# A change to a kernel

A Trainium2 kernel in raw Bass. Each change is traced through the code before it is run; then its result is given, and at the end why.

## The inputs

From the reference program:

~~~python
kernel_name = 'mk_sandwich_d1_jaxref_r4_bc5a52'
~~~

The reference program's inputs, by name, type and shape:

~~~text
L0_attn_x: float32 [8, 512, 512]
L0_attn_Wq: float32 [512, 512]
L0_attn_bq: float32 [512]
L0_attn_Wk: float32 [128, 512]
L0_attn_bk: float32 [128]
L0_attn_Wv: float32 [128, 512]
L0_attn_bv: float32 [128]
L0_attn_Wo: float32 [512, 512]
L0_attn_bo: float32 [512]
L0_ffn_wa: float32 [512, 16]
L0_ffn_rg: float32 [16, 512, 256]
L0_ffn_rgb: float32 [16, 256]
L0_ffn_rw1: float32 [16, 512, 256]
L0_ffn_rb1: float32 [16, 256]
L0_ffn_rw2: float32 [16, 256, 512]
L0_ffn_rb2: float32 [16, 512]
L0_ffn_sg: float32 [2, 512, 256]
L0_ffn_sgb: float32 [2, 256]
L0_ffn_sw1: float32 [2, 512, 256]
L0_ffn_sb1: float32 [2, 256]
L0_ffn_sw2: float32 [2, 256, 512]
L0_ffn_sb2: float32 [2, 512]
~~~

## The kernel

This version passes the check below. Parts that the changes do not touch are left out, as marked.

~~~python
import numpy as np
import concourse.bass as bass
from concourse import mybir
from contextlib import ExitStack
from itertools import islice, zip_longest
F32 = mybir.dt.float32
F32R = mybir.dt.float32r
BF16 = mybir.dt.bfloat16
I32 = mybir.dt.int32
ALU = mybir.AluOpType
ACT = mybir.ActivationFunctionType
AX = mybir.AxisListType
B, T, D = 8, 512, 512
NQ, NKV, HD, GROUP = 16, 4, 32, 4
E, F, SH = 16, 256, 2
NT = B * T // 128
NS = 2 * NT + E - 1
NSLOT = 7
XW = 516
EPS = 1e-5
SCALE = float(HD) ** -0.5
NP = 8
SPLIT = ((0, 0), (0, 1), (1, 0))
class Once:
    def __init__(self, e):
        self.e, self.seen = e, {}
    def wait_ge(self, sem, value):
        if value > self.seen.get(id(sem), 0):
            self.seen[id(sem)] = value
            self.e.wait_ge(sem, value)
class Tally:
    def __init__(self, sem):
        self.sem, self.n = sem, 0
    def up(self, by=1):
        self.n += by
        return by
def interleave(*threads):
    live = [[g, w, 0.0] for g, w in threads]
    while live:
        for t in list(live):
            t[2] += t[1]
            while t[2] >= 1.0:
                t[2] -= 1.0
                try:
                    next(t[0])
                except StopIteration:
                    live.remove(t)
                    break
class Banks:
    def __init__(self, first, n):
        self.first, self.n, self.at = first, n, -1
        self.busy, self.had = [False] * n, [None] * n
    def take(self, step):
        self.at += 1
        while self.busy[self.at % self.n]:
            assert not all(self.busy)
            self.at += 1
        i = self.at % self.n
        before, self.had[i], self.busy[i] = self.had[i], step, True
        return self.first + i, before
    def done(self, bank):
        self.busy[bank - self.first] = False
class Plan:
    def __init__(self):
        self.steps, self.nth, self.counts = [], {}, {}
        self.bank, self.before, self.slot, self.slot_before = {}, {}, {}, {}
    def add(self, *step):
        self.steps.append(step)
        n = self.counts[step[0]] = self.counts.get(step[0], 0) + 1
        self.nth[step] = n
        return step
    def on(self, banks, step, name=None):
        self.bank[step], self.before[step] = banks.take(name or step)
        return self.bank[step]
MAX_TILES = (*((g, h, n, i) for g in range(2) for h, n, i in ((0, 4, 0), (0, 2, 1), (2, 2, 1))),
             *((g, h, 1, i) for g in range(2) for i in (2, 3) for h in range(4)))
NMAX = len(MAX_TILES)
MAX_OF = (14, NMAX)
def score_tiles(qh, kc):
    if kc == 2 * qh + 1:
        return ((0, 0, 4, 128), (1, 0, 4, 128))
    return ((0, 0, 2, 256), (0, 2, 2, 256), (1, 0, 2, 256), (1, 2, 2, 256))
def on_diagonal(qh, kc):
    return kc >= 2 * qh
def plan_attention():
    P = Plan()
    G, M, U, PS = Banks(0, 3), Banks(3, 2), Banks(5, 1), Banks(0, NP)
    def chain(*gens):
        for g in gens:
            yield from g
    def wait(n):
        for _ in range(n):
            yield
    def beside(*gens):
        for _ in zip_longest(*gens):
            yield
    def claim(*step, name=None):
        while all(G.busy):
            yield
        P.add(*step)
        P.on(G, step, name)
    def freed(*step):
        G.done(P.bank[step])
# ... lines 104 to 163 left out
    def move(b, c, qh):
        P.add("qmove", b, c, qh)
        yield
    def maxima(b, p):
        def turn(g):
            while all(M.busy):
                yield
            s = P.add("maxT", b, g)
            P.on(M, s)
            yield
            P.add("mTcp", b, g)
            M.done(P.bank[s])
# ... lines 176 to 195 left out
        def values(qh, kc, slots):
            s = P.add("pv", b, p, qh, kc)
            for i in slots:
                PS.done(i)
                PS.had[i] = s
            if kc == 2 * qh + 1:
                P.add("yev", b, p, qh)
# ... lines 203 to 293 left out
    def rest():
        for j in range(5):
            P.add("late", j)
            yield
    def early():
        for x_ in range(SH):
            P.add("wload", x_)
            yield
            for j in range(6):
                P.add("wsplit", x_, j)
                yield
                yield
    def zeros(b):
        for n in range(NS * b // (B - 1), NS * (b + 1) // (B - 1)):
            P.add("zero", n)
            yield
# ... lines 310 to 314 left out
    H = 27
# ... lines 316 to 342 left out
def plan_moe():
    P = Plan()
    GU, TR, OU = Banks(0, 3), Banks(3, 2), Banks(5, 3)
    N = SH * NT
    def router():
        s = P.add("route", 0)
        P.on(GU, s, "rank")
        P.bank["count"], P.before["count"] = GU.take("count")
        yield
        P.add("route", 1)
        GU.done(P.bank[s])
        GU.done(P.bank["count"])
        yield
        for j in range(2, 14):
            P.add("route", j)
            yield
    def shared():
        for n in range(N + 2):
            if n < N:
                s = P.add("up", n)
                GU.done(P.on(GU, s))
            if 0 <= n - 1 < N:
                s = P.add("turn", n - 1)
                TR.done(P.on(TR, s))
            if 0 <= n - 2 < N:
                m = n - 2
                if m % SH == 0:
                    s = P.add("cT", m // SH)
                    TR.done(P.on(TR, s))
                    P.on(OU, ("down", m), ("out", m // SH))
                else:
                    P.bank["down", m] = P.bank["down", m - 1]
                P.add("down", m)
                if m % SH == SH - 1:
                    OU.done(P.bank["down", m])
            yield
    def spread():
        for t in range(NT):
            while ("down", SH * t + SH - 1) not in P.nth or ("route", 8) not in P.nth:
                yield
            P.add("spread", t)
            yield
    route = router()
    next(route)
    interleave((route, 1), (shared(), 1), (spread(), 1))
    for j in range(-1, NS + 2):
        if j + 1 < NS:
            s = P.add("take", j + 1)
            TR.done(P.on(TR, s))
        if 0 <= j < NS:
            s = P.add("rup", j)
            GU.done(P.on(GU, s))
        if 0 <= j - 1 < NS:
            s = P.add("rturn", j - 1)
            TR.done(P.on(TR, s))
        if 0 <= j - 2 < NS:
            s = P.add("rdown", j - 2)
            OU.done(P.on(OU, s))
    return P
def program(nc, x, wq, bq, wk, bk, wv, bv, wo, bo, wa, w1, b1, w2, b2, rb, trig, trigk, sel, out):
    XT = nc.dram_tensor("xt_scratch", [NT, 128, 1024], F32, kind="Internal").ap()
    XN = nc.dram_tensor("xn_scratch", [NT, 128, D], F32, kind="Internal").ap()
    X1 = nc.dram_tensor("x1_scratch", [NT, 128, D], F32, kind="Internal").ap()
    XS = nc.dram_tensor("xs_scratch", [NS * 128, XW], F32, kind="Internal").ap()
    YT = nc.dram_tensor("yt_scratch", [2 * NT * 128 + NS * 128, D], F32, kind="Internal").ap()
    x_t = x.rearrange("b (i p) d -> (b i) p d", p=128)
    out_t = out.rearrange("b (i p) d -> (b i) p d", p=128)
    PA, PM = plan_attention(), plan_moe()
    ctx = ExitStack()
    with ctx:
        def sem(name):
            return ctx.enter_context(nc.semaphore(name))
        def sems(name, n):
            return [sem(f"{name}{i}") for i in range(n)]
        bank = [ctx.enter_context(nc.psum_tensor(f"bank{i}", [128, 512], F32)) for i in range(8)]
        oh = ctx.enter_context(nc.sbuf_tensor("oh", [128, 2, NT, E], BF16))
        pw = ctx.enter_context(nc.sbuf_tensor("pw", [128, 2, NT], F32))
        iw = ctx.enter_context(nc.sbuf_tensor("iw", [128, 4, E], F32))
        ident = ctx.enter_context(nc.sbuf_tensor("ident", [128, 128], F32))
        ones = ctx.enter_context(nc.sbuf_tensor("ones", [2, 128], F32R))
        mhalf = ctx.enter_context(nc.sbuf_tensor("mhalf", [128, 4], F32))
        def here():
            return -(-nc.sbuf_base // 32) * 32
# ... lines 426 to 430 left out
        dve_own = sem("dve_own")
        pool_own = sem("pool_own")
# ... lines 433 to 452 left out
        with actx:
            def sb(name, shape, dt=F32):
                return actx.enter_context(nc.sbuf_tensor(name, shape, dt))
# ... lines 456 to 511 left out
            wst = nc.alloc_sbuf_tensor_at("wst", [128, 3072], F32, offset=low)
# ... lines 513 to 515 left out
        with fctx:
            def sb2(name, shape, dt=F32):
                return fctx.enter_context(nc.sbuf_tensor(name, shape, dt))
            assert here() == low
            sb2("taken", [128, 5 * 3072])
            wr = sb2("wr", [128, 3, 3072])
            ring = nc.alloc_sbuf_tensor_at("ring", [128, NSLOT, 3072], F32, offset=low + 12288)
            acc = sb2("acc", [128, NT, 512])
            comb = sb2("comb", [128, NT, E])
            bs = sb2("bs", [2, SH, 1024], F32R)
            rb_s = sb2("rb_s", [48, 512], F32R)
# ... lines 527 to 544 left out
            idx = sb2("idx", [128, 4], I32)
            upper = sb2("upper", [128, 128], BF16)
            one_b = sb2("one_b", [128, 128], BF16)
            bst3 = sb2("bst3", [128, 2, 6])
            mv3 = sb2("mv3", [128, 2, 2])
            ve3 = sb2("ve3", [128, 2])
            rs3 = sb2("rs3", [128, 2])
        NF = 4
        cmb2 = wr[:, 2, 0:NT * E].rearrange("p (t e) -> p t e", e=E)
        xr3 = xs[:, :, :, :].rearrange("p a b c -> p (a b) c")
        yo = wst[:, 0:1536].rearrange("p (a b) -> p a b", a=3)
        zx = wr[:, :, :].rearrange("p a b -> p (a b)")[:, 0:NF * 3 * 512].rearrange("p (s k d) -> p s k d", s=NF, k=3)
        YT_t = YT[0:2 * NT * 128, :].rearrange("(k i p) d -> k i p d", k=2, p=128)
        comb_dve, wd_pool, m_dve, up_pool = sem("comb_dve"), sem("wd_pool"), sem("m_dve"), sem("up_pool")
        rank_pe, cnt_pe, rank_dve, route_dve = sem("rank_pe"), sem("cnt_pe"), sem("rank_dve"), sem("route_dve")
        io_pool = sem("io_pool")
        d_b, b_act, b_dve = sem("d_b"), sem("b_act"), sem("b_dve")
        d_xt, d_xs, d_sc = sems("d_xt", 2), sems("d_xs", 2), sems("d_sc", 2)
        up_pe, gl_act, h_dve = sem("up_pe"), sem("gl_act"), sem("h_dve")
        turn_pe, hT_hi, hT_lo = sem("turn_pe"), sem("hT_hi"), sem("hT_lo")
        cT_pe, cT_act, down_pe, acc_dve, row_dve = sem("cT_pe"), sem("cT_act"), sem("down_pe"), sem("acc_dve"), sem("row_dve")
        d_wr, d_xr2, d_ys = sems("d_wr", 8), sems("d_xr2", 4), sems("d_ys", 3)
        take_pe, xg_act, idx_dve, ohj_dve = sem("take_pe"), sem("xg_act"), sem("idx_dve"), sem("ohj_dve")
        rup_pe, rgl_act, rh_dve = sem("rup_pe"), sem("rgl_act"), sem("rh_dve")
        rturn_pe, hr_act, rdown_pe, yo_dve = sem("rturn_pe"), sem("hr_act"), sem("rdown_pe"), sem("yo_dve")
        d_zy, d_zx = sems("d_zy", NF), sems("d_zx", NF)
        d_o = sems("d_o", NF)
        f_pool, f_mean, f_rs, f_out = sem("f_pool"), sem("f_mean"), sem("f_rs"), sem("f_out")
        read_by = {"xT": (xT_lo, "xTlo"), "max": (max_dve, "max"), "maxT": (mT_act, "mTcp"), "rb": (yn_dve, "ynm"),
                   "wo": (x1_dve, "x1"), "xnT": (xt_lo, "xtlo"), "rt": (lg_act, "lg"), "lgT": (af_act, "af"), "s": (s_exp, "s")}
        def bank_free(w, step):
            was = PA.before[step]
            if was is None:
                return
            if was[0] == "v":
                w.wait_ge(v_act, was[1] + 1)
            elif was[0] == "k":
                w.wait_ge(rope_in, 5 * was[1] + 1)
            elif was[0] == "qh":
                w.wait_ge(rope_in, 5 * was[1] + 2 + 2 * was[2] + was[3])
            else:
                sem_, reader = read_by[was[0]]
                w.wait_ge(sem_, PA.nth[(reader, *(was[1:3] if was[0] == "wo" else was[1:]))])
        moe_read_by = {"up": h_dve, "turn": hT_lo, "cT": cT_act, "out": acc_dve, "take": xg_act, "rup": rh_dve,
                       "rturn": hr_act, "rdown": yo_dve}
        def moe_bank_free(w, step):
            was = PM.before[step]
            if was is None:
                return
            if was in ("rank", "count"):
                w.wait_ge(rank_dve, 2)
            elif was[0] == "out":
                w.wait_ge(acc_dve, was[1] + 1)
            else:
                w.wait_ge(moe_read_by[was[0]], PM.nth[was])
        def resources(b, i):
            if b == B - 1 and i % 2:
                return 1, i // 2, xrb, x1b, xnb, xt2b, bst5, mv5, nb5, rs5
            return 0, 4 * b + (i if b < B - 1 else i // 2), xr0, x10, xn0, xt20, bst2, mv2, nb2, rs2
        def tile_before(b, i):
            if b == B - 1:
                return (b, i - 2) if i >= 2 else (b - 1, 3) if i == 0 else None
            return (b, i - 1) if i else (b - 1, 3) if b else None
        def nth(kind, key):
            return PA.nth[(kind, *key)]
        SPLITS = {"wv": (1, 1), "wk": (2, 2), "wq": (3, 3), "bv": (6, 4), "wo": (7, 5), "wa": (8, 6), "bo": (11, 7), "sel": (12, 7)}
        def q_moved(w, n, c):
            w.wait_ge(d_q[c][0], 96 * n)
            w.wait_ge(d_q[c][1], 96 * n)
        def first_region_free(w):
            w.wait_ge(q_pe, 4 * B)
            w.wait_ge(st_lo, 3 * B)
            for c in range(2):
                q_moved(w, B, c)
            w.wait_ge(d_k[0], 96 * (B // 2))
            w.wait_ge(d_k[1], 96 * (B // 2))
        def attention_over(w):
            w.wait_ge(rt_pe, NT)
            w.wait_ge(af_act, NT)
            w.wait_ge(ch_dve, 3 * B)
            w.wait_ge(rs2_, NT)
            w.wait_ge(w_dve, 6 * SH)
            w.wait_ge(d_zf, 16 * (NS - 1))
            for R, n in ((0, NT - 2), (1, 2)):
                w.wait_ge(d_s1[R], 16 * n)
                w.wait_ge(d_s2[R], 16 * n)
                w.wait_ge(d_s3[R], 16 * n)
        def row_table(j):
            return j % 4, j % 2, j % 3
# ... lines 634 to 642 left out
        def queries(ap, qh, kc):
            v = ap.rearrange("p (h q) -> p h q", h=2)
            return v[:, :, 128:256] if kc == 2 * qh + 1 else v
        def values_of(b, p, qh):
            return yT[:, b % 2, 2 * p:2 * p + 2, 256 * qh:256 * qh + 256]
        def pvs(b, p):
            return 12 * b + 6 * p + 6
        def pwb(n):
            return pw[:, n, :].rearrange("p (t o) -> p t o", o=1).to_broadcast([128, NT, E])
        def bc(a):
            return a.to_broadcast([128, 4, E])
        block = ctx.enter_context(nc.Block())
        @block.sync
        def _(e):
# ... lines 657 to 667 left out
            def fetch_x(b, i):
                R, n, xr = resources(b, i)[:3]
                if tile_before(b, i):
                    w.wait_ge(x1_dve, nth("x1", tile_before(b, i)))
                elif R:
                    first_region_free(w)
                else:
                    w.wait_ge(act_ld, SPLITS["bo"][0])
                e.dma_start(xr[:, :], x_t[4 * b + i]).then_inc(d_xr[R], 16)
            for step in PA.steps:
# ... lines 678 to 700 left out
                elif kind == "mTcp":
                    b, g = a
                    G = 4 * b + g
# ... lines 704 to 740 left out
                elif kind == "wload":
# ... lines 742 to 746 left out
                    e.dma_start(wst[:, 0:2048], w1[x_]).then_inc(d_w, 16)
                    e.dma_start(wst[:, 2048:3072], w2[x_]).then_inc(d_w, 16)
            attention_over(w)
            bw = wst[0:2, 0:1024]
# ... lines 751 to 755 left out
            w.wait_ge(b_act, 3 * SH)
            e.dma_start(wst[0:48, 0:512], rb).then_inc(d_b, 16)
            e.dma_start(b2r[:, :], b2[SH:SH + E, 0, :]).then_inc(d_b, 16)
            def load(t):
                if t < NT:
                    if t >= 2:
                        w.wait_ge(up_pe, SH * (t - 1))
                    e.dma_start(xt[:, t % 2, :].bitcast(F32), XT[t]).then_inc(d_xt[t % 2], 16)
            def load_rows(t):
                if t < NT:
                    s = t % 2
                    if t >= 2:
                        w.wait_ge(d_sc[s], 32 * (t // 2))
                        w.wait_ge(acc_dve, t - 1)
                    for n in range(2):
                        e.dma_start(xs[:, s, n, 0:512], XN[t]).then_inc(d_xs[s], 16)
            load(0)
            load(1)
            load_rows(0)
            load_rows(1)
            def fetch_rows(j):
                if j < NS:
                    s = j % 4
                    if j < 4:
                        w.wait_ge(down_pe, SH * NT)
                        w.wait_ge(acc_dve, NT)
                        w.wait_ge(d_sc[0], 16 * NT)
                        w.wait_ge(d_sc[1], 16 * NT)
                    else:
                        w.wait_ge(take_pe, j - 3)
                        w.wait_ge(idx_dve, j - 3)
                    e.dma_start(xr3[:, s, :], XS[128 * j:128 * j + 128, :]).then_inc(d_xr2[s], 16)
            def fetch_w(j):
                if j < NS:
                    w.wait_ge(route_dve, 9)
                    if j >= NSLOT:
                        w.wait_ge(rdown_pe, j - NSLOT + 1)
                    elif j >= 3:
                        w.wait_ge(down_pe, SH * NT)
                    ex = e.value_load(tab[0:1, 0, j:j + 1], min_val=0, max_val=E - 1)
                    sl = e.value_load(tab[0:1, 1, j:j + 1], min_val=0, max_val=NSLOT - 1)
                    fl = e.value_load(tab[0:1, 2, j:j + 1], min_val=0, max_val=1)
                    e.dma_start(ring[:, bass.ds(sl, 1), 0:2048], w1[bass.ds(ex + SH, 1)], cond=fl).then_inc(d_wr[j % 8], 16)
                    e.dma_start(ring[:, bass.ds(sl, 1), 2048:3072], w2[bass.ds(ex + SH, 1)], cond=fl).then_inc(d_wr[j % 8], 16)
            started = False
            for step in PM.steps:
                kind, n = step
                if kind == "up" and n % SH == SH - 1:
                    load(n // SH + 2)
                elif kind == "spread":
                    load_rows(n + 2)
                elif kind == "take":
                    if not started:
                        started = True
                        for j in range(NSLOT):
                            if j < 4:
                                fetch_rows(j)
                            fetch_w(j)
                    fetch_rows(n + 4)
                elif kind == "rdown":
                    fetch_w(n + NSLOT)
            def routed_over():
                w.wait_ge(rdown_pe, NS)
                w.wait_ge(yo_dve, NS)
                for i in range(8):
                    w.wait_ge(d_wr[i], 32 * len(range(i, NS, 8)))
            def fetch(t):
                if t < NT:
                    s = t % NF
                    if t < NF:
                        routed_over()
                    else:
                        w.wait_ge(f_out, t - NF + 1)
                    e.dma_start(zx[:, s, 2, :], X1[t]).then_inc(d_zx[s], 16)
                    for i in range(3):
                        w.wait_ge(d_ys[i], 16 * len(range(i, NS, 3)))
                    for k in range(2):
                        e.dma_start(zx[:, s, k, :], YT_t[k, t]).then_inc(d_zy[s], 16)
            for t in range(NF):
                fetch(t)
            for t in range(NT):
                w.wait_ge(f_out, t + 1)
                e.dma_start(out_t[t], acc[:, t, :]).then_inc(d_o[t % NF], 16)
                fetch(t + NF)
            for s in range(NF):
                e.wait_ge(d_o[s], 16 * (NT // NF))
        @block.scalar
        def _(e):
            w = Once(e)
            def split_hi(name):
                n, dst = wload_of[name]
                w.wait_ge(ld[n], 16)
                e.activation(dst(0), staged[name], ACT.Copy).then_inc(act_ld, 1)
            def bias(dst, a_, q, n, load, before, minus):
                row = rc[0:2, 0, 0:n]
                w.wait_ge(load, 16)
                if before:
                    w.wait_ge(act_ld, before)
                e.activation(row, a_, ACT.Copy).then_inc(act_ld, 1)
                w.wait_ge(dve_ld, minus)
                e.activation(dst[0:2, :], q, ACT.Copy).then_inc(act_ld, 1)
                w.wait_ge(act_ld, before + 2 if before else 5)
                e.activation(dst[0:1, :], row[0:1, :], ACT.Copy).then_inc(act_ld, 1)
# ... lines 859 to 861 left out
            for step in PA.steps:
# ... lines 863 to 895 left out
                elif kind == "mTcp":
                    b, g = a
                    G = 4 * b + g
# ... lines 899 to 1011 left out
            for step in PM.steps:
# ... lines 1013 to 1028 left out
                elif kind == "take":
# ... lines 1030 to 1033 left out
                    else:
                        w.wait_ge(up_pe, SH * NT)
                    e.activation(xg[:, q, 0:512], bank[PM.bank[step]][:, :], ACT.Copy).then_inc(xg_act, 1)
                elif kind == "rup":
                    q = n % 2
                    w.wait_ge(rup_pe, n + 1)
                    w.wait_ge(h_dve, SH * NT)
                    if n >= 2:
                        w.wait_ge(rh_dve, n - 1)
                    e.activation(gl[:, q, :], bank[PM.bank[step]][:, 0:256], ACT.Gelu).then_inc(rgl_act, 1)
                elif kind == "rturn":
                    q = n % 2
                    w.wait_ge(rturn_pe, n + 1)
                    if n >= 2:
                        w.wait_ge(rdown_pe, n - 1)
                    else:
                        w.wait_ge(down_pe, SH * NT)
                    e.activation(hr[:, q, 0, :], bank[PM.bank[step]][:, 0:256], ACT.Copy).then_inc(hr_act, 1)
        @block.vector
        def _(e):
            w = Once(e)
            chain = Tally(dve_own)
            def split_lo(name, hi):
                dst = wload_of[name][1]
                w.wait_ge(act_ld, hi)
                e.tensor_tensor(dst(1), staged[name], dst(0), ALU.subtract).then_inc(dve_ld, 1)
            split_lo("wv", 1)
            split_lo("wk", 2)
            split_lo("wq", 3)
            w.wait_ge(act_ld, 4)
            e.tensor_tensor(bv_q, bv_a, rc[0:2, 0, 0:128], ALU.subtract).then_inc(dve_ld, 1)
            e.memset(ones[:, :].bitcast(F32), 1.0).then_inc(dve_const, 1)
            e.memset(ov[:, :, :], 0.0).then_inc(dve_const, 1)
# ... lines 1067 to 1069 left out
            def rope_first(pa, ra, ba, tab_, n, waits_for):
                for j in range(2):
                    i = e.scalar_tensor_tensor(rp[0:n, j, :], pa[ra, :], ba, tab_[ra, j, :], ALU.add, ALU.mult)
                    i.then_inc(chain.sem if waits_for is None or j == 0 else rope_in, 1)
                    if waits_for is None or j == 0:
                        chain.up()
# ... lines 1076 to 1093 left out
            for step in PA.steps:
# ... lines 1095 to 1132 left out
                elif kind in ("max", "maxdo"):
# ... lines 1134 to 1139 left out
                    G = 4 * b + 2 * p + g_
# ... lines 1141 to 1259 left out
            def done():
                w.wait_ge(dve_own, chain.n)
# ... lines 1262 to 1285 left out
            def scan(n, st_, size, src, dst):
                done()
                e.tensor_tensor(dst[:, n:size], src[:, n:size], src[:, 0:size - n], ALU.add).then_inc(dve_own, chain.up())
                e.tensor_copy(dst[:, 0:n], src[:, 0:n]).then_inc(dve_own, chain.up())
# ... lines 1290 to 1375 left out
            for step in PM.steps:
# ... lines 1377 to 1379 left out
                elif kind == "up":
                    w.wait_ge(gl_act, n + 1)
                    if n >= 2:
                        w.wait_ge(turn_pe, n - 1)
                    e.tensor_tensor(hb[:, n % 2, :], bank[PM.bank[step]][:, 256:512], gl[:, n % 2, :], ALU.mult).then_inc(h_dve, 1)
                elif kind == "turn":
                    w.wait_ge(hT_hi, n + 1)
                    e.tensor_tensor(hT[:, n % 2, 1, :], bank[PM.bank[step]][:, 0:256], hT[:, n % 2, 0, :], ALU.subtract).then_inc(hT_lo, 1)
                elif kind == "down" and n % SH == SH - 1:
                    t, s = n // SH, (n // SH) % 2
                    w.wait_ge(down_pe, n + 1)
                    w.wait_ge(d_xs[s], 32 * (t // 2 + 1))
                    e.tensor_tensor(acc[:, t, :], bank[PM.bank[step]][:, :], xs[:, s, 0, 0:512], ALU.add).then_inc(acc_dve, 1)
                    w.wait_ge(wd_pool, 2)
                    w.wait_ge(dve_own, 1)
                    for k in range(2):
                        e.tensor_copy(xs[:, s, k, 512:514], wd[:, k, t, :]).then_inc(row_dve, 1)
                elif kind == "take":
                    s, q, _ = row_table(n)
                    w.wait_ge(d_xr2[s], 16 * (n // 4 + 1))
                    if n >= 4:
                        w.wait_ge(yo_dve, n - 3)
                        w.wait_ge(d_ys[(n - 4) % 3], 16 * ((n - 4) // 3 + 1))
                    e.tensor_copy(wcol[:, s:s + 1], xr3[:, s, 512:513]).then_inc(dve_own, chain.up())
                    w.wait_ge(wd_pool, 2)
                    e.tensor_scalar(pcol[:, s:s + 1], xr3[:, s, 513:514], 0.0, own[:, n:n + 1],
                                    ALU.is_equal, ALU.mult).then_inc(dve_own, chain.up())
                    done()
                    e.scalar_tensor_tensor(idx[:, s:s + 1], xr3[:, s, 513:514], -1.0, pcol[:, s:s + 1], ALU.add, ALU.add).then_inc(idx_dve, 1)
                    w.wait_ge(route_dve, 5)
                    if n >= 2:
# ... lines 1411 to 1413 left out
                elif kind == "rup":
                    q = n % 2
                    w.wait_ge(rgl_act, n + 1)
                    if n >= 2:
                        w.wait_ge(rturn_pe, n - 1)
                    e.tensor_tensor(hb[:, q, :], bank[PM.bank[step]][:, 256:512], gl[:, q, :], ALU.mult).then_inc(rh_dve, 1)
                elif kind == "rdown":
                    s, q, o = row_table(n)
                    w.wait_ge(rdown_pe, n + 1)
                    if n >= 3:
                        w.wait_ge(d_ys[o], 16 * (n // 3))
                    e.tensor_scalar(yo[:, o, :], bank[PM.bank[step]][:, :], wcol[:, s:s + 1], None, ALU.mult).then_inc(yo_dve, 1)
            for t in range(NT):
                s, q, a = t % NF, t % 2, acc[:, t, :]
                w.wait_ge(f_pool, t + 1)
                e.tensor_tensor(a, a, zx[:, s, 1, :], ALU.add).then_inc(dve_own, chain.up())
                done()
                e.bn_stats(bst3[:, q, :], a).then_inc(dve_own, chain.up())
                done()
                e.bn_aggr(mv3[:, q, :], bst3[:, q, :]).then_inc(dve_own, chain.up())
                done()
                if t >= 2:
                    w.wait_ge(f_rs, t - 1)
                e.tensor_scalar(ve3[:, q:q + 1], mv3[:, q, 1:2], EPS, None, ALU.add).then_inc(f_mean, 1)
                w.wait_ge(f_rs, t + 1)
                e.tensor_scalar(a, a, mv3[:, q, 0:1], rs3[:, q:q + 1], ALU.subtract, ALU.mult).then_inc(dve_own, chain.up())
                done()
                w.wait_ge(d_zx[s], 16 * (t // NF + 1))
                e.tensor_tensor(a, a, zx[:, s, 2, :], ALU.add).then_inc(f_out, 1)
        @block.gpsimd
        def _(e):
            w = Once(e)
# ... lines 1446 to 1448 left out
            e.affine_select(out=ident[:, :], in_=ident[:, :], compare_op=ALU.not_equal, fill=1.0, base=0, pattern=[[-1, 128]],
                            channel_multiplier=1).then_inc(pool_const, 1)
            e.memset(mhalf[:, :], -0.5).then_inc(pool_const, 1)
            e.iota(iw[:, :, :], pattern=[[0, 4], [-1, E]], base=E, channel_multiplier=0,
                   allow_small_or_imprecise_dtypes=True).then_inc(pool_const, 1)
            e.memset(msk[:, :], 0.0).then_inc(pool_own, chain.up())
            w.wait_ge(pool_own, chain.n)
            e.affine_select(out=msk[:, :], in_=msk[:, :], compare_op=ALU.is_ge, fill=-1e30, base=0,
                            pattern=[[-1, 128]], channel_multiplier=1).then_inc(pool_const, 1)
            e.memset(idb[:, :], 0.0).then_inc(pool_own, chain.up())
            w.wait_ge(pool_own, chain.n)
            e.affine_select(out=idb[:, :], in_=idb[:, :], compare_op=ALU.not_equal, fill=1.0, base=0, pattern=[[-1, 128]],
                            channel_multiplier=1).then_inc(pool_const, 1)
            for step in PA.steps:
                kind, a = step[0], step[1:]
# ... lines 1464 to 1483 left out
                elif kind == "s":
# ... lines 1485 to 1491 left out
                    e.affine_select(out=v, in_=v, compare_op=ALU.is_ge, fill=0.0, base=0, pattern=pat,
                                    channel_multiplier=-1).then_inc(s_sel, 1)
                elif kind in ("ln1", "x1"):
                    mv_, nb_, rs_ = resources(*a)[7:10]
# ... lines 1496 to 1498 left out
                    if kind == "x1":
                        w.wait_ge(x1_dve, PA.nth[step])
                        w.wait_ge(xz_act, PA.nth[step])
                        w.wait_ge(rs1, nth("ln1", a))
                    e.tensor_scalar(nb_[:, :], mv_[:, 1:2], EPS, None, ALU.add).then_inc(pool_own, chain.up())
                    w.wait_ge(pool_own, chain.n)
                    e.tensor_tensor(rs_[:, :], nb_[:, :], mhalf[:, 0:1], ALU.pow).then_inc(pool_own, chain.up())
                    w.wait_ge(pool_own, chain.n)
                    e.tensor_scalar(nb_[:, :], mv_[:, 0:1], rs_[:, 0:1], -1.0, ALU.mult, ALU.mult).then_inc(
                        rs1 if kind == "ln1" else rs2_, 1)
            attention_over(w)
            e.iota(wd[:, :, :, 1], pattern=[[NT * 128, 2], [128, NT]], base=1, channel_multiplier=1,
                   allow_small_or_imprecise_dtypes=True).then_inc(wd_pool, 1)
            e.iota(own[:, :], pattern=[[128, 80]], base=2 * NT * 128 + 1, channel_multiplier=1,
                   allow_small_or_imprecise_dtypes=True).then_inc(wd_pool, 1)
            io = wr[:, 1, 0:1280]
            e.memset(upper[:, :], 1.0).then_inc(up_pool, 1)
            w.wait_ge(up_pool, 1)
            e.affine_select(out=upper[:, :], in_=upper[:, :], compare_op=ALU.is_gt, fill=0.0, base=0, pattern=[[1, 128]],
                            channel_multiplier=-1).then_inc(up_pool, 1)
            e.memset(one_b[:, :], 1.0).then_inc(up_pool, 1)
            e.iota(io[:, 0:512], pattern=[[0, E], [128, 32]], base=0, channel_multiplier=0,
# ... lines 1521 to 1530 left out
            for step in PM.steps:
                kind, n = step
                if kind == "spread":
                    s = n % 2
                    w.wait_ge(route_dve, 3)
                    w.wait_ge(row_dve, 2 * n + 2)
                    w.wait_ge(dve_own, 1)
                    for k in range(2):
                        e.indirect_dma_start(XS, bass.IndirectOffsetOnAxis(ap=pos[:, k, n:n + 1], axis=0), xs[:, s, k, :],
                                             None).then_inc(d_sc[s], 16)
                elif kind == "rdown":
                    s, q, o = row_table(n)
                    w.wait_ge(yo_dve, n + 1)
                    w.wait_ge(idx_dve, n + 1)
                    e.indirect_dma_start(YT, bass.IndirectOffsetOnAxis(ap=idx[:, s:s + 1], axis=0), yo[:, o, :], None).then_inc(d_ys[o], 16)
            for t in range(NT):
                s, q = t % NF, t % 2
                w.wait_ge(d_zy[s], 32 * (t // NF + 1))
                e.tensor_tensor(zx[:, s, 1, :], zx[:, s, 0, :], zx[:, s, 1, :], ALU.add).then_inc(f_pool, 1)
                w.wait_ge(f_mean, t + 1)
                if t >= 2:
                    w.wait_ge(f_out, t - 1)
                e.tensor_tensor(rs3[:, q:q + 1], ve3[:, q:q + 1], mhalf[:, 0:1], ALU.pow).then_inc(f_rs, 1)
        @block.tensor
        def _(e):
            w = Once(e)
            def products(ps, n, lhs, rhs, first=True, last=True):
                for k in range(n):
                    for j, (a_, b_) in enumerate(SPLIT):
                        m = e.matmul(ps, lhs(a_, k), rhs(b_, k), start=first and k == 0 and j == 0, stop=last and k == n - 1 and j == 2)
                return m
# ... lines 1562 to 1785 left out
def kernel(**inputs):
# ... lines 1787 to 1789 left out
    A = "L0_attn_"
    S = "L0_ffn_"
    def halves(w, heads):
        return w.reshape((heads, 2, 16) + w.shape[1:])
    def chunks(w):
        return np.ascontiguousarray(w.reshape(-1, 128, w.shape[-1]).transpose(1, 0, 2).reshape(128, -1))
# ... lines 1796 to 1807 left out
    def two(v):
        return np.ascontiguousarray(np.broadcast_to(v[..., None, :], v.shape[:-1] + (2, v.shape[-1])))
# ... lines 1810 to 1816 left out
    ins = {
# ... lines 1818 to 1822 left out
        "trig": np.repeat(cs, 8, axis=0), "trigk": np.tile(np.repeat(cs, 4, axis=0), (2, 1, 1)), "sel": sel.reshape(128, 512),
# ... lines 1824 to 1826 left out
    for name, v in ins.items():
        v = np.ascontiguousarray(v)
        arrays["in_" + name] = v
        args.append(nc.dram_tensor("in_" + name, v.shape, mybir.dt.from_np(v.dtype), kind="ExternalInput").ap())
    args.append(nc.dram_tensor("out_0", (B, T, D), mybir.dt.float32, kind="ExternalOutput").ap())
# ... lines 1832 to 1835 left out
~~~

## The check

Each version is built for the chip and then run in the instruction-level simulator with its race detector on. The run must end, and the outputs must be finite and agree with the reference within bounds. A version can fail by a data race, a semaphore race, a deadlock, NaN or inf, wrong values, a read of memory that it has not written, or a refusal by the build. The simulator fills memory that was never written with NaN and refuses most reads of bytes that still belong to an earlier tile.

## Change 1, to the kernel above

~~~diff
--- before.py
+++ after.py
@@ -404,9 +404,8 @@
     XN = nc.dram_tensor("xn_scratch", [NT, 128, D], F32, kind="Internal").ap()
     X1 = nc.dram_tensor("x1_scratch", [NT, 128, D], F32, kind="Internal").ap()
     XS = nc.dram_tensor("xs_scratch", [NS * 128, XW], F32, kind="Internal").ap()
-    YT = nc.dram_tensor("yt_scratch", [2 * NT * 128 + NS * 128, D], F32, kind="Internal").ap()
+    Z = nc.dram_tensor("z_scratch", [NT * 128 + 128, D], F32, kind="Internal").ap()
     x_t = x.rearrange("b (i p) d -> (b i) p d", p=128)
-    out_t = out.rearrange("b (i p) d -> (b i) p d", p=128)
     PA, PM = plan_attention(), plan_moe()
     ctx = ExitStack()
     with ctx:
@@ -520,7 +519,7 @@
             sb2("taken", [128, 5 * 3072])
             wr = sb2("wr", [128, 3, 3072])
             ring = nc.alloc_sbuf_tensor_at("ring", [128, NSLOT, 3072], F32, offset=low + 12288)
-            acc = sb2("acc", [128, NT, 512])
+            x1s = sb2("x1s", [128, NT, 512])
             comb = sb2("comb", [128, NT, E])
             bs = sb2("bs", [2, SH, 1024], F32R)
             rb_s = sb2("rb_s", [48, 512], F32R)
@@ -545,16 +544,21 @@
             idx = sb2("idx", [128, 4], I32)
             upper = sb2("upper", [128, 128], BF16)
             one_b = sb2("one_b", [128, 128], BF16)
-            bst3 = sb2("bst3", [128, 2, 6])
-            mv3 = sb2("mv3", [128, 2, 2])
-            ve3 = sb2("ve3", [128, 2])
-            rs3 = sb2("rs3", [128, 2])
-        NF = 4
+            bst3 = sb2("bst3", [128, NT, 6])
+            mv3 = sb2("mv3", [128, NT, 2])
+            rs3 = sb2("rs3", [128, NT])
+            nb3 = sb2("nb3", [128, NT])
+        NG = NT // 4
         cmb2 = wr[:, 2, 0:NT * E].rearrange("p (t e) -> p t e", e=E)
         xr3 = xs[:, :, :, :].rearrange("p a b c -> p (a b) c")
         yo = wst[:, 0:1536].rearrange("p (a b) -> p a b", a=3)
-        zx = wr[:, :, :].rearrange("p a b -> p (a b)")[:, 0:NF * 3 * 512].rearrange("p (s k d) -> p s k d", s=NF, k=3)
-        YT_t = YT[0:2 * NT * 128, :].rearrange("(k i p) d -> k i p d", k=2, p=128)
+        zs = wst[:, 1536:3072].rearrange("p (a b) -> p a b", a=3)
+        zf = ring[:, :, :].rearrange("p a b -> p (a b)")[:, 0:NT * 512].rearrange("p (t d) -> p t d", t=NT)
+        Z_g = Z[0:NT * 128, :].rearrange("(g p i) d -> g p (i d)", g=NG, p=128)
+        X1_g = X1.rearrange("t p d -> (t p) d").rearrange("(g p i) d -> g p (i d)", g=NG, p=128)
+        out_g = out.rearrange("b t d -> (b t) d").rearrange("(g p i) d -> g p (i d)", g=NG, p=128)
+        def group(v, g, lo=0, hi=4):
+            return v[:, 4 * g + lo:4 * g + hi, :].rearrange("p t d -> p (t d)")
         comb_dve, wd_pool, m_dve, up_pool = sem("comb_dve"), sem("wd_pool"), sem("m_dve"), sem("up_pool")
         rank_pe, cnt_pe, rank_dve, route_dve = sem("rank_pe"), sem("cnt_pe"), sem("rank_dve"), sem("route_dve")
         io_pool = sem("io_pool")
@@ -562,14 +566,14 @@
         d_xt, d_xs, d_sc = sems("d_xt", 2), sems("d_xs", 2), sems("d_sc", 2)
         up_pe, gl_act, h_dve = sem("up_pe"), sem("gl_act"), sem("h_dve")
         turn_pe, hT_hi, hT_lo = sem("turn_pe"), sem("hT_hi"), sem("hT_lo")
-        cT_pe, cT_act, down_pe, acc_dve, row_dve = sem("cT_pe"), sem("cT_act"), sem("down_pe"), sem("acc_dve"), sem("row_dve")
+        cT_pe, cT_act, down_pe, zs_dve, row_dve = sem("cT_pe"), sem("cT_act"), sem("down_pe"), sem("zs_dve"), sem("row_dve")
+        d_zs, d_x1 = sems("d_zs", 3), sem("d_x1")
         d_wr, d_xr2, d_ys = sems("d_wr", 8), sems("d_xr2", 4), sems("d_ys", 3)
         take_pe, xg_act, idx_dve, ohj_dve = sem("take_pe"), sem("xg_act"), sem("idx_dve"), sem("ohj_dve")
         rup_pe, rgl_act, rh_dve = sem("rup_pe"), sem("rgl_act"), sem("rh_dve")
         rturn_pe, hr_act, rdown_pe, yo_dve = sem("rturn_pe"), sem("hr_act"), sem("rdown_pe"), sem("yo_dve")
-        d_zy, d_zx = sems("d_zy", NF), sems("d_zx", NF)
-        d_o = sems("d_o", NF)
-        f_pool, f_mean, f_rs, f_out = sem("f_pool"), sem("f_mean"), sem("f_rs"), sem("f_out")
+        d_zg, d_o = sems("d_zg", NG), sem("d_o")
+        f_mean, f_rs, f_x1, f_out = sem("f_mean"), sem("f_rs"), sem("f_x1"), sem("f_out")
         read_by = {"xT": (xT_lo, "xTlo"), "max": (max_dve, "max"), "maxT": (mT_act, "mTcp"), "rb": (yn_dve, "ynm"),
                    "wo": (x1_dve, "x1"), "xnT": (xt_lo, "xtlo"), "rt": (lg_act, "lg"), "lgT": (af_act, "af"), "s": (s_exp, "s")}
         def bank_free(w, step):
@@ -585,7 +589,7 @@
             else:
                 sem_, reader = read_by[was[0]]
                 w.wait_ge(sem_, PA.nth[(reader, *(was[1:3] if was[0] == "wo" else was[1:]))])
-        moe_read_by = {"up": h_dve, "turn": hT_lo, "cT": cT_act, "out": acc_dve, "take": xg_act, "rup": rh_dve,
+        moe_read_by = {"up": h_dve, "turn": hT_lo, "cT": cT_act, "out": zs_dve, "take": xg_act, "rup": rh_dve,
                        "rturn": hr_act, "rdown": yo_dve}
         def moe_bank_free(w, step):
             was = PM.before[step]
@@ -594,7 +598,7 @@
             if was in ("rank", "count"):
                 w.wait_ge(rank_dve, 2)
             elif was[0] == "out":
-                w.wait_ge(acc_dve, was[1] + 1)
+                w.wait_ge(zs_dve, was[1] + 1)
             else:
                 w.wait_ge(moe_read_by[was[0]], PM.nth[was])
         def resources(b, i):
@@ -766,7 +770,7 @@
                     s = t % 2
                     if t >= 2:
                         w.wait_ge(d_sc[s], 32 * (t // 2))
-                        w.wait_ge(acc_dve, t - 1)
+                        w.wait_ge(zs_dve, t - 1)
                     for n in range(2):
                         e.dma_start(xs[:, s, n, 0:512], XN[t]).then_inc(d_xs[s], 16)
             load(0)
@@ -778,7 +782,7 @@
                     s = j % 4
                     if j < 4:
                         w.wait_ge(down_pe, SH * NT)
-                        w.wait_ge(acc_dve, NT)
+                        w.wait_ge(zs_dve, NT)
                         w.wait_ge(d_sc[0], 16 * NT)
                         w.wait_ge(d_sc[1], 16 * NT)
                     else:
@@ -802,6 +806,12 @@
                 kind, n = step
                 if kind == "up" and n % SH == SH - 1:
                     load(n // SH + 2)
+                elif kind == "down" and n % SH == SH - 1:
+                    t = n // SH
+                    w.wait_ge(zs_dve, t + 1)
+                    if t == 0:
+                        e.dma_start(Z[NT * 128:NT * 128 + 128, :], zs[:, 0, :]).then_inc(d_zs[0], 16)
+                    e.dma_start(Z[128 * t:128 * t + 128, :], zs[:, t % 3, :]).then_inc(d_zs[t % 3], 16)
                 elif kind == "spread":
                     load_rows(n + 2)
                 elif kind == "take":
@@ -812,33 +822,23 @@
                                 fetch_rows(j)
                             fetch_w(j)
                     fetch_rows(n + 4)
+                    if n % 8 == 4 and n // 8 < NG:
+                        g = n // 8
+                        e.dma_start(group(x1s, g), X1_g[g]).then_inc(d_x1, 16)
                 elif kind == "rdown":
                     fetch_w(n + NSLOT)
-            def routed_over():
-                w.wait_ge(rdown_pe, NS)
-                w.wait_ge(yo_dve, NS)
-                for i in range(8):
-                    w.wait_ge(d_wr[i], 32 * len(range(i, NS, 8)))
-            def fetch(t):
-                if t < NT:
-                    s = t % NF
-                    if t < NF:
-                        routed_over()
-                    else:
-                        w.wait_ge(f_out, t - NF + 1)
-                    e.dma_start(zx[:, s, 2, :], X1[t]).then_inc(d_zx[s], 16)
-                    for i in range(3):
-                        w.wait_ge(d_ys[i], 16 * len(range(i, NS, 3)))
-                    for k in range(2):
-                        e.dma_start(zx[:, s, k, :], YT_t[k, t]).then_inc(d_zy[s], 16)
-            for t in range(NF):
-                fetch(t)
-            for t in range(NT):
-                w.wait_ge(f_out, t + 1)
-                e.dma_start(out_t[t], acc[:, t, :]).then_inc(d_o[t % NF], 16)
-                fetch(t + NF)
-            for s in range(NF):
-                e.wait_ge(d_o[s], 16 * (NT // NF))
+            w.wait_ge(rdown_pe, NS)
+            for i in range(8):
+                w.wait_ge(d_wr[i], 32 * len(range(i, NS, 8)))
+            for i in range(3):
+                w.wait_ge(d_ys[i], 16 * len(range(i, NS, 3)))
+            for g in range(NG):
+                e.dma_start(group(zf, g), Z_g[g]).then_inc(d_zg[g], 16)
+            for g in range(NG):
+                for h in range(2):
+                    w.wait_ge(f_out, 4 * g + 2 * h + 2)
+                    e.dma_start(out_g[g][:, 1024 * h:1024 * h + 1024], group(zf, g, 2 * h, 2 * h + 2)).then_inc(d_o, 16)
+            e.wait_ge(d_o, 16 * 2 * NG)
         @block.scalar
         def _(e):
             w = Once(e)
@@ -1049,6 +1049,10 @@
                     else:
                         w.wait_ge(down_pe, SH * NT)
                     e.activation(hr[:, q, 0, :], bank[PM.bank[step]][:, 0:256], ACT.Copy).then_inc(hr_act, 1)
+            w.wait_ge(d_x1, 16 * NG)
+            for t in range(NT):
+                w.wait_ge(f_rs, t // 4 + 1)
+                e.activation(x1s[:, t, :], x1s[:, t, :], ACT.Identity, bias=nb3[:, t:t + 1]).then_inc(f_x1, 1)
         @block.vector
         def _(e):
             w = Once(e)
@@ -1389,7 +1393,9 @@
                     t, s = n // SH, (n // SH) % 2
                     w.wait_ge(down_pe, n + 1)
                     w.wait_ge(d_xs[s], 32 * (t // 2 + 1))
-                    e.tensor_tensor(acc[:, t, :], bank[PM.bank[step]][:, :], xs[:, s, 0, 0:512], ALU.add).then_inc(acc_dve, 1)
+                    if t >= 3:
+                        w.wait_ge(d_zs[t % 3], 16 * (t // 3 + (t % 3 == 0)))
+                    e.tensor_tensor(zs[:, t % 3, :], bank[PM.bank[step]][:, :], xs[:, s, 0, 0:512], ALU.add).then_inc(zs_dve, 1)
                     w.wait_ge(wd_pool, 2)
                     w.wait_ge(dve_own, 1)
                     for k in range(2):
@@ -1423,23 +1429,21 @@
                     if n >= 3:
                         w.wait_ge(d_ys[o], 16 * (n // 3))
                     e.tensor_scalar(yo[:, o, :], bank[PM.bank[step]][:, :], wcol[:, s:s + 1], None, ALU.mult).then_inc(yo_dve, 1)
-            for t in range(NT):
-                s, q, a = t % NF, t % 2, acc[:, t, :]
-                w.wait_ge(f_pool, t + 1)
-                e.tensor_tensor(a, a, zx[:, s, 1, :], ALU.add).then_inc(dve_own, chain.up())
-                done()
-                e.bn_stats(bst3[:, q, :], a).then_inc(dve_own, chain.up())
-                done()
-                e.bn_aggr(mv3[:, q, :], bst3[:, q, :]).then_inc(dve_own, chain.up())
-                done()
-                if t >= 2:
-                    w.wait_ge(f_rs, t - 1)
-                e.tensor_scalar(ve3[:, q:q + 1], mv3[:, q, 1:2], EPS, None, ALU.add).then_inc(f_mean, 1)
-                w.wait_ge(f_rs, t + 1)
-                e.tensor_scalar(a, a, mv3[:, q, 0:1], rs3[:, q:q + 1], ALU.subtract, ALU.mult).then_inc(dve_own, chain.up())
-                done()
-                w.wait_ge(d_zx[s], 16 * (t // NF + 1))
-                e.tensor_tensor(a, a, zx[:, s, 2, :], ALU.add).then_inc(f_out, 1)
+            def last(g):
+                for t in range(4 * g, 4 * g + 4):
+                    w.wait_ge(f_rs, g + 1)
+                    w.wait_ge(f_x1, t + 1)
+                    e.scalar_tensor_tensor(zf[:, t, :], zf[:, t, :], rs3[:, t:t + 1], x1s[:, t, :], ALU.mult, ALU.add).then_inc(f_out, 1)
+            for g in range(NG):
+                w.wait_ge(d_zg[g], 16)
+                for t in range(4 * g, 4 * g + 4):
+                    e.bn_stats(bst3[:, t, :], zf[:, t, :]).then_inc(dve_own, chain.up())
+                for t in range(4 * g, 4 * g + 4):
+                    w.wait_ge(dve_own, chain.n - 3 + t % 4)
+                    e.bn_aggr(mv3[:, t, :], bst3[:, t, :]).then_inc(f_mean, 1)
+                if g:
+                    last(g - 1)
+            last(NG - 1)
         @block.gpsimd
         def _(e):
             w = Once(e)
@@ -1507,9 +1511,9 @@
                     e.tensor_scalar(nb_[:, :], mv_[:, 0:1], rs_[:, 0:1], -1.0, ALU.mult, ALU.mult).then_inc(
                         rs1 if kind == "ln1" else rs2_, 1)
             attention_over(w)
-            e.iota(wd[:, :, :, 1], pattern=[[NT * 128, 2], [128, NT]], base=1, channel_multiplier=1,
+            e.iota(wd[:, :, :, 1], pattern=[[0, 2], [128, NT]], base=1, channel_multiplier=1,
                    allow_small_or_imprecise_dtypes=True).then_inc(wd_pool, 1)
-            e.iota(own[:, :], pattern=[[128, 80]], base=2 * NT * 128 + 1, channel_multiplier=1,
+            e.iota(own[:, :], pattern=[[0, 80]], base=NT * 128 + 1, channel_multiplier=1,
                    allow_small_or_imprecise_dtypes=True).then_inc(wd_pool, 1)
             io = wr[:, 1, 0:1280]
             e.memset(upper[:, :], 1.0).then_inc(up_pool, 1)
@@ -1542,15 +1546,23 @@
                     s, q, o = row_table(n)
                     w.wait_ge(yo_dve, n + 1)
                     w.wait_ge(idx_dve, n + 1)
-                    e.indirect_dma_start(YT, bass.IndirectOffsetOnAxis(ap=idx[:, s:s + 1], axis=0), yo[:, o, :], None).then_inc(d_ys[o], 16)
-            for t in range(NT):
-                s, q = t % NF, t % 2
-                w.wait_ge(d_zy[s], 32 * (t // NF + 1))
-                e.tensor_tensor(zx[:, s, 1, :], zx[:, s, 0, :], zx[:, s, 1, :], ALU.add).then_inc(f_pool, 1)
-                w.wait_ge(f_mean, t + 1)
-                if t >= 2:
-                    w.wait_ge(f_out, t - 1)
-                e.tensor_tensor(rs3[:, q:q + 1], ve3[:, q:q + 1], mhalf[:, 0:1], ALU.pow).then_inc(f_rs, 1)
+                    if n:
+                        w.wait_ge(d_ys[(n - 1) % 3], 16 * ((n - 1) // 3 + 1))
+                    else:
+                        for i in range(3):
+                            w.wait_ge(d_zs[i], 16 * (len(range(i, NT, 3)) + (i == 0)))
+                    e.indirect_dma_start(Z, bass.IndirectOffsetOnAxis(ap=idx[:, s:s + 1], axis=0), yo[:, o, :], None,
+                                         compute_op=ALU.add).then_inc(d_ys[o], 16)
+            for g in range(NG):
+                c_ = slice(4 * g, 4 * g + 4)
+                w.wait_ge(f_mean, 4 * g + 4)
+                e.tensor_scalar(nb3[:, c_], mv3[:, c_, 1], EPS, None, ALU.add).then_inc(pool_own, chain.up())
+                w.wait_ge(pool_own, chain.n)
+                e.tensor_tensor(rs3[:, c_], nb3[:, c_], mhalf[:, :], ALU.pow).then_inc(pool_own, chain.up())
+                w.wait_ge(pool_own, chain.n)
+                e.tensor_scalar(nb3[:, c_], mv3[:, c_, 0], -1.0, None, ALU.mult).then_inc(pool_own, chain.up())
+                w.wait_ge(pool_own, chain.n)
+                e.tensor_tensor(nb3[:, c_], nb3[:, c_], rs3[:, c_], ALU.mult).then_inc(f_rs, 1)
         @block.tensor
         def _(e):
             w = Once(e)
~~~

### Trace

1. Hunks in order.
 - DRAM: `YT` becomes `Z` of NT*128+128 = 4224 rows; `out_t` goes.
 - SBUF: `acc` becomes `x1s`, same shape. `bst3`, `mv3` and `rs3` widen to NT = 32, `nb3` is new, `ve3` goes.
 - Views: `zs` = wst columns 1536:3072, `zf` = the first 16384 floats of `ring`, plus `Z_g`, `X1_g`, `out_g` and `group`.
 - Semaphores: `zs_dve` replaces `acc_dve`. `d_zs`, `d_x1`, `d_zg` and `f_x1` are new, and `d_o` becomes single. `d_zy`, `d_zx` and `f_pool` go.
 - Bank release, `load_rows` and `fetch_rows` now name `zs_dve`.
 - Sync: a new `down` branch stores `zs` to `Z`, X1 groups load at `take`, and the tail is new.
 - Scalar: 32 Identity activations.
 - Vector: `down` writes a ring of three `zs` slots, and the last norm is regrouped.
 - GpSimd: new iota values, an accumulating scatter into `Z`, and group statistics.

2. Row indices. For a real row, `wd` gives 1+128t+p, and idx subtracts 1, leaving token 128t+p. For a row whose id reads 0, idx = -1 + `own` = 4096+p, at most 4223, inside `Z`. Could one scatter repeat a destination? The Trainium skill (DMA page) says a repeated row in one accumulating DMA lands only one addend. Dummy rows differ by partition. Real rows of one tile should be one expert's distinct tokens, but `route` is partly left out. Nothing printed repeats a row.

3. Accumulates between DMAs. The skill also says an accumulate beside another access of the same bytes loses writes unless the earlier semaphore is awaited. Scatter n waits `d_ys[(n - 1) % 3]` at 16*((n-1)//3+1): n=1 gives d_ys[0] ≥ 16, n=78 gives d_ys[2] ≥ 16*26. Each scatter is therefore chained to the one before it. Scatter 0 waits every `d_zs`: lane 0 at 16*12, lane 1 at 16*11, lane 2 at 16*10. Tiles 0,3,..,30 are 11 stores plus the extra store of the dummy rows, so lane 0 is 12. The counts agree, and the dummy rows are written before any add.

4. `zs` slot reuse on Vector. t=3 waits d_zs[0] ≥ 16*(1+1) = 32, both stores of tile 0. t=4 waits d_zs[1] ≥ 16. t=6 waits d_zs[0] ≥ 48, stores of 0 (two) and 3. t=31 waits d_zs[1] ≥ 160, ten stores 1..28. Only full totals are awaited, and the next store on a lane cannot be issued before the Vector write that waits for it. This lane arithmetic is sound.

5. New blocking wait on sync: `w.wait_ge(zs_dve, t + 1)` at each odd `down`. Can sync reach the work that Vector needs for that increment? Vector's `down` waits `d_xs[s]` at 32*(t//2+1) before its add. `d_xs` is raised only in `load_rows`, called on sync for t=0 and t=1 before the loop, then by `elif kind == "spread": load_rows(n + 2)`. So the position of `spread` against `down` in PM.steps decides.

6. The plan by hand. `next(route)` adds route 0. `interleave` has three threads of weight 1, each advanced once per round in the order route, shared, spread. An early round k adds ("route", k+1), then shared n=k: up k, turn k-1, at even k a cT, down k-2, then possibly one spread.
 - Round 3: down 1 (t=0). spread 0 is not allowed, as ("route", 8) is absent.
 - Round 5: down 3 (t=1). Still no spread.
 - Round 7: route 8, up 7, turn 6, down 5 (t=2), and only then spread 0, whose conditions ("down", 1) and ("route", 8) now hold.
 So ("down", 5) precedes ("spread", 0) in PM.steps, and that in turn is the first spread.

7. Sync along that list. At down 1 it waits zs_dve 1. Vector needs d_xs[0] ≥ 32, supplied by `load_rows(0)` (two DMAs of 16). At down 3 it waits zs_dve 2, with d_xs[1] ≥ 32 from `load_rows(1)`. At down 5 it waits zs_dve 3. Vector at the same step needs d_xs[0] ≥ 32*(2//2+1) = 64. The second 32 on d_xs[0] comes from `load_rows(2)`, issued by sync at spread 0, one entry after the wait. Sync waits for Vector's third `zs_dve`, and Vector waits for a DMA that sync has not issued.

8. Is there another way out? No other printed line raises `d_xs`, and the sync MoE loop is printed whole. `Once` skips a wait only for a value no higher than one already waited for; 64 is higher than any before for Vector and 3 is for sync. Vector raises `zs_dve` once per odd `down` in the printed branch, so it stands at 2. Before the change sync had no branch at `down`: it ran on to spread 0, where `load_rows(2)` asked for d_sc[0] ≥ 32 and acc_dve ≥ 1. Those come from GpSimd's spread 0 and Vector's down 1, neither needing down 5. The cycle belongs to the new wait.

9. Tail, briefly. `zf` is 65536 bytes within ring's 86016. Its loads follow rdown_pe 79, every `d_wr` and every `d_ys`, so PE reads and weight writes are over. Row 512g+4p+i is the same mapping in `Z_g`, `X1_g` and `out_g`. X1 groups load at take 4,12,..,60, eight in all, matching `d_x1` ≥ 128. bn_aggr waits chain.n-3..chain.n, one per bn_stats. `f_out` at 4g+2h+2 covers each half, and `d_o` ends at 256. `last(g - 1)` needs f_rs g, which comes from aggregates already issued. No second cycle appears there.

10. Legality and space. The accumulating indirect DMA is issued from GpSimd, where the skill puts accumulate (SWDGE only). GpSimd statistics use SBUF only, with [128,4] operands matching `mhalf`. Identity takes a [128,1] bias. SBUF grows by about 1.2 KB per partition (bst3 720, mv3 240, rs3 120, nb3 128, less ve3's 8); the total cannot be formed. `zs` columns lie beyond the printed bias uses of `wst` (0:1024), and its earlier weight readers are ordered through `attention_over` on sync before the `d_xs` loads. Any scratch in the unseen `route` lines stays open.

11. Weighing. The cycle of steps 5 to 8 holds on every schedule, because it rests on program order and counts alone: sync at ("down", 5) wants zs_dve 3, Vector wants d_xs[0] = 64, and the supplier is sync's next entry. The only open points are unseen scratch and the space total. The forecast is that the run stops in the shared-expert phase at token tile 2, with sync and Vector waiting on each other.

Verdict before the run: it deadlocks (chance of passing: 3 in 100).

### Result

The version deadlocked.

~~~text
DeadlockException: Deadlock detected!
simulate(): machine quiescent with 8 timeline(s) still parked — deadlock:
  Core 0: DVE waits for SP, SP waits for DVE.
  Core 0: DVE is stuck at I-11565 (TensorTensor, kernel.py:1398): d_xs0 (Sem198) is 32 and must be >= 64. SP I-828 (DMACopy, kernel.py:775) would add 16, but comes 1 instruction after I-826, where SP is stuck; 29 more instructions would add to it.
  Core 0: SP is stuck at I-826 (DMACopy, kernel.py:814): zs_dve (Sem211) is 2 and must be >= 3. DVE I-11565 (TensorTensor, kernel.py:1398) would add 1, but DVE is stuck at it; 29 more instructions would add to it.
  Core 0: ACT is stuck at I-8110 (EventSemaphore, just before kernel.py:1023): turn_pe (Sem205) is 8 and must be >= 9. PE I-20713 (Matmult, kernel.py:1741) would add 1, but comes 2 instructions after I-20711, where PE is stuck; 55 more instructions would add to it.
  Core 0: PE is stuck at I-20711 (EventSemaphore, just before kernel.py:1741): h_dve (Sem204) is 8 and must be >= 9. DVE I-11577 (TensorTensor, kernel.py:1388) would add 1, but comes 8 instructions after I-11565, where DVE is stuck; 55 more instructions would add to it.
  Core 0: PL is stuck at I-14502 (RegisterMove, just before kernel.py:1543): row_dve (Sem212) is 4 and must be >= 6. DVE I-11566 (TensorCopy, kernel.py:1402) would add 1, but comes 1 instruction after I-11565, where DVE is stuck; 59 more instructions would add to it.
~~~

## Trying a fix

Steps 5 to 8 of the trace already found this fault. SP's `zs_dve` ≥ 3 at ("down", 5) stands one instruction before its `load_rows(2)`, which raises `d_xs0` to the 64 that DVE needs. The `Z` stores must follow `load_rows(n + 2)` at `spread`, whose wait already covers `zs_dve` ≥ n + 1.

~~~diff
--- before.py
+++ after.py
@@ -807,12 +807,10 @@
                 if kind == "up" and n % SH == SH - 1:
                     load(n // SH + 2)
-                elif kind == "down" and n % SH == SH - 1:
-                    t = n // SH
-                    w.wait_ge(zs_dve, t + 1)
-                    if t == 0:
-                        e.dma_start(Z[NT * 128:NT * 128 + 128, :], zs[:, 0, :]).then_inc(d_zs[0], 16)
-                    e.dma_start(Z[128 * t:128 * t + 128, :], zs[:, t % 3, :]).then_inc(d_zs[t % 3], 16)
                 elif kind == "spread":
                     load_rows(n + 2)
+                    w.wait_ge(zs_dve, n + 1)
+                    if n == 0:
+                        e.dma_start(Z[NT * 128:NT * 128 + 128, :], zs[:, 0, :]).then_inc(d_zs[0], 16)
+                    e.dma_start(Z[128 * n:128 * n + 128, :], zs[:, n % 3, :]).then_inc(d_zs[n % 3], 16)
                 elif kind == "take":
                     if not started:
~~~

Tile 2 now needs only the load at spread 0. Tile t reuses the slot stored at spread t - 3, which sync reaches before the load at spread t - 2 that the same Vector step needs, so no cycle returns. The store counts stay 12, 11 and 10 on the three lanes. The remaining risk is a second fault in the accumulating scatters, the regrouped norm or the left-out route lines, none of which the stopped run reached; the build already settled the space. Chance of passing: 84 in 100.

The patched version passed the check.

The run confirms the cure and the rest of the change together, not on a chip. No part of change 1 is given up, though the `Z` stores are issued later. "must follow" is false: the stores could precede `load_rows(n + 2)`, which itself waits for `zs_dve` n + 1, though not at n = 30 or 31. "needs only" omits `down_pe` ≥ 6. "none of which the stopped run reached" is false for `route`: PE, DVE and PL stood beyond ("route", 8), PL at spread 2.

## Why change 1 failed

A queue blocked on a wait cannot issue the later DMA that would satisfy it; this follows from the code, and the runs bear it out. Before the change `acc` kept one block per tile, so sync had no store to place and waited at `spread` only for older tiles. A chip would hang too: the Trainium skill's page on hangs lists unsatisfiable semaphore waits as a cause.

The trace in hindsight. Steps 6 and 7 decided it, and both hold: the rounds give the order of the two entries, and the counts close the cycle.

The patched version keeps the tail, the accumulating scatter and the SBUF layout. Of the two doubts that step 11 left open, the space total was settled by the first build, and unseen scratch in `wst` by this pass, for the check only. Step 2's expectation that no scatter repeats a row rests on left-out `route` lines, as the step itself says, so step 11's "The only open points" leaves one out.

To carry over. When a blocking wait is added to a queue that also issues loads, expand the step list by hand and check that the awaited increment does not depend, directly or through another engine, on anything which that queue issues only after the wait.
